# A change to a kernel

A Trainium2 kernel in raw Bass. Each change is traced through the code before it is run; then its result is given, and at the end why.

## The inputs

From the reference program:

~~~python
kernel_name = 'mk_conv_preact_d2_conv_nhwc256_r4_a4f553'
~~~

The reference program's inputs, by name, type and shape:

~~~text
x: float32 [8, 32, 32, 64]
L0_conv_wg: float32 [3, 3, 64]
L0_conv_wg1: float32 [3, 3, 64]
L0_conv_g_gamma: float32 [64]
L0_conv_g_beta: float32 [64]
L0_conv_g_mean: float32 [64]
L0_conv_g_var: float32 [64]
L0_conv_g1_gamma: float32 [64]
L0_conv_g1_beta: float32 [64]
L0_conv_g1_mean: float32 [64]
L0_conv_g1_var: float32 [64]
L0_conv_out_gamma: float32 [64]
L0_conv_out_beta: float32 [64]
L0_conv_out_mean: float32 [64]
L0_conv_out_var: float32 [64]
L1_conv_W: float32 [3, 3, 64, 64]
L1_conv_b: float32 [64]
~~~

## The kernel

This version passes the check below. Parts that the changes do not touch are left out, as marked.

~~~python
from contextlib import ExitStack
from concourse import mybir
B, H, W, C = 8, 32, 32, 64
TILES = 2
BT = B // TILES
N = W * C
HALF = N // 2
BANK = 512
CP = 4
CG = C // CP
PITCH = C + 2
ROWS = W + 2
STEPS = 5
DT = 0.2
BN_EPS, GN1_EPS, GN2_EPS = 1e-3, 1e-5, 1e-5
GROUPS = 32
PER_GROUP = H * W * (C // GROUPS)
PAIRS = W // 2
HP = H + 2
NCOEF = 7
# ... lines 21 to 44 stand in the diff
    ALU, ACT, AX = mybir.AluOpType, mybir.ActivationFunctionType, mybir.AxisListType
    jobs = job_table()
    job_no = {name: i for i, (name, _) in enumerate(jobs)}
# ... lines 48 to 52 left out
    with ExitStack() as ctx:
        def sb(name, shape, dt=f32):
            return ctx.enter_context(nc.sbuf_tensor(name, shape, dt))
        def sem(name):
            return ctx.enter_context(nc.semaphore(name))
        coef = sb("coef", [128, TILES, NCOEF, N])
        state = sb("state", [128, TILES, 2, ROWS, PITCH])
        ring = sb("ring", [128, RING, N])
        hi = sb("hi", [128, (PAIRS + 1) * BT * HP], f32r)
        lo = sb("lo", [128, (PAIRS + 1) * BT * HP], f32r)
        sobel_m = sb("sobel_m", [128, 4, 128], f32r)
# ... lines 64 to 66 left out
        smooth = sb("smooth", [128, CP, 32])
        diff = sb("diff", [128, CP, 32])
# ... lines 69 to 72 left out
        ones = sb("ones", [128, 128])
# ... lines 74 to 77 left out
        bn4o = sb("bn4o", [CP, 2, 2 * CG])
        bnp = sb("bnp", [128, 2, 2, CG])
        outp = sb("outp", [128, 5])
        outw = sb("outw", [128, 4])
        gsum = sb("gsum", [128, TILES, 4, GROUPS])
        rs_in = sb("rs_in", [128, GROUPS])
# ... lines 84 to 86 left out
        wred = sb("wred", [128, 8])
        stats = sb("stats", [128, BT, 6])
        mv = sb("mv", [128, TILES, BT, 2])
        minus16 = sb("minus16", [128, 1])
        gn2 = sb("gn2", [128, TILES, 6, BT])
# ... lines 92 to 99 stand in the diff
        wtern = coef[:, 1, 6, 18 * C:27 * C]
        sT = [state[:, t, 1, :, :].rearrange("p r q -> p (r q)")[:, 0:N] for t in range(TILES)]
        gT = [ring[:, 0, :], ring[:, 1, :]]
        gN = [coef[:, t, 6, :] for t in range(TILES)]
        g1N = sT
        def h_at(t, k, dw=0, dc=0, w0=0, w1=W):
            return state[:, t, k % 2, 1 + dw + w0:1 + dw + w1, 1 + dc:1 + dc + C]
        def wc(ap):
            return ap.rearrange("p (w c) -> p w c", c=C)
        def half(ap, h):
            return ap[:, h * HALF:(h + 1) * HALF]
        def slot_ap(name):
            return psum[:, slot_of[name], :]
        taps_in, bn_in, outp_in, wl_in = sem("taps_in"), sem("bn_in"), sem("outp_in"), sem("wl_in")
        x_loaded = [sem("x_loaded0"), sem("x_loaded1")]
        x_again = [sem("x_again0"), sem("x_again1")]
        out_stored = sem("out_stored")
        pe_job = sem("pe_job")
        slot_free = [sem(f"slot_free{q}") for q in range(SLOTS)]
        pool_step, dve_step, act_step = sem("pool_step"), sem("dve_step"), sem("act_step")
# ... lines 120 to 125 stand in the diff
        s_ready, s_hi, s_lo, s_halo = sem("s_ready"), sem("s_hi"), sem("s_lo"), sem("s_halo")
        s_reordered, den_const = sem("s_reordered"), sem("den_const")
        rs_asked, rs_given = sem("rs_asked"), sem("rs_given")
        bn4_ready, outw_ready = sem("bn4_ready"), sem("outw_ready")
        sobel_m_ready, dense_m_ready = sem("sobel_m_ready"), sem("dense_m_ready")
        c14_ready, u_ready, y_ready, sb_ready, d_ready, coef_ready = (sem(n) for n in (
            "c14_ready", "u_ready", "y_ready", "sb_ready", "d_ready", "coef_ready"))
        product, ring_free = sem("product"), sem("ring_free")
        halo_ready, s_scaled = sem("halo_ready"), sem("s_scaled")
        wabs_ready, kept_ready, alpha_ready, tern_ready = (sem(n) for n in (
            "wabs_ready", "kept_ready", "alpha_ready", "tern_ready"))
        mv_ready, q_ready, norm_ready, xn_ready, xh_ready, xl_ready = (sem(n) for n in (
            "mv_ready", "q_ready", "norm_ready", "xn_ready", "xh_ready", "xl_ready"))
        pads_ready, odd_ready, sum_ready = sem("pads_ready"), sem("odd_ready"), sem("sum_ready")
        def wait_job(eng, name):
            eng.wait_ge(pe_job, job_no[name] + 1)
        def wait_reader(eng, name):
            eng.wait_ge(slot_free[slot_of[name]], uses_before[name] + 1)
        def frees(ins, name):
            ins.then_inc(slot_free[slot_of[name]], 1)
# ... lines 146 to 162 stand in the diff
            for i, col in enumerate(out_cols):
                for k in range(2):
                    sp.dma_start(outp[64 * k:64 * k + 64, i:i + 1], col).then_inc(outp_in, 16)
            for t in range(TILES):
                sp.wait_ge(product, products_through(STEPS - 1, t) - products_of(STEPS - 1) + 1)
                sp.dma_start(coef[:, t, 1, :], x_nat[t]).then_inc(x_again[t], 16)
            for t in range(TILES):
                for h in range(2):
                    wait_reader(sp, f"tb_{t}_{h}")
                    sp.dma_start(half(out_nat[t], h), half(coef[:, t, 4, :], h)).then_inc(out_stored, 16)
            sp.wait_ge(out_stored, 16 * 2 * TILES)
        @blk.gpsimd
        def _(pool):
            steps = [0]
            def then(ins):
                steps[0] += 1
                ins.then_inc(pool_step, 1)
                pool.wait_ge(pool_step, steps[0])
# ... lines 181 to 185 left out
            nc.gpsimd.memset(minus16[:, :], -(2 * DT) ** 2).then_inc(den_const, 1)
            then(nc.gpsimd.memset(spread4[:, :, :], 0.0))
            select(spread4[:, :, :], [[-1, CP], [0, 32]], 0, 1, 1.0).then_inc(spread_ready, 1)
            then(nc.gpsimd.memset(block[:, :, :], 1.0))
            then(select(block[:, :, :], [[-32, CP], [0, 32]], 0, 1, 0.0, ALU.is_ge))
            then(select(block[:, :, :], [[32, CP], [0, 32]], 31, -1, 0.0, ALU.is_ge))
            then(nc.gpsimd.memset(near[:, :, :, :], 0.0))
# ... lines 193 to 199 stand in the diff
            then(select(smooth[:, :, :], [[-32, CP], [-1, 32]], 0, 1, 2.0))
            then(select(smooth[:, :, :], [[-32, CP], [-1, 32]], -1, 1, 1.0))
            then(select(smooth[:, :, :], [[-32, CP], [-1, 32]], 1, 1, 1.0))
            then(times_block(smooth[:, :, :]))
            then(select(smooth[:, :, :], [[-32, CP], [FAR, 32]], -1, 1, 2.0))
            select(smooth[:, :, :], [[-32, CP], [FAR, 32]], -30 - 31 * FAR, 1, 2.0).then_inc(sobel_src, 1)
            then(nc.gpsimd.memset(diff[:, :, :], 0.0))
            then(select(diff[:, :, :], [[-32, CP], [-1, 32]], -1, 1, 1.0))
            then(select(diff[:, :, :], [[-32, CP], [-1, 32]], 1, 1, -1.0))
            then(times_block(diff[:, :, :]))
# ... lines 210 to 215 stand in the diff
                part = pairavg[64 * k:64 * k + 64, :, :, :]
                then(select(part, [[0, 2], [-2, GROUPS], [0, 2]], 0, 1, 0.0, ALU.is_ge))
                select(part, [[0, 2], [2, GROUPS], [0, 2]], 1, -1, 0.0, ALU.is_ge).then_inc(pairavg_ready, 1)
                pool.wait_ge(pairavg_ready, k + 1)
            wait_job(pool, "gx_1_1")
            nc.gpsimd.memset(hi[:, :].bitcast(f32), 0.0).then_inc(pads_ready, 1)
            nc.gpsimd.memset(lo[:, :].bitcast(f32), 0.0).then_inc(pads_ready, 1)
        @blk.scalar
        def _(act):
            steps, asked = [0], [0]
            def then(ins):
                steps[0] += 1
                ins.then_inc(act_step, 1)
                act.wait_ge(act_step, steps[0])
            def copy(dst, src, func=ACT.Copy, **kw):
                return nc.scalar.activation(dst, src, func, **kw)
            def rsqrt_first(p, n):
                asked[0] += 1
                act.wait_ge(rs_asked, asked[0])
                then(copy(rs_ln[0:p, 0:n], rs_in[0:p, 0:n], ACT.Ln))
                copy(rs_y[0:p, 0:n], rs_ln[0:p, 0:n], ACT.Exp, scale=-0.5).then_inc(rs_given, 1)
            def square_of(t):
                act.wait_ge(xm_ready, t + 1)
                copy(wc(square), h_at(t, 0), ACT.Square).then_inc(sq_ready, 1)
            def wrap(t, k, done):
                s = state[:, t, k % 2, :, :]
                copy(s[:, 0, 1:1 + C], s[:, W, 1:1 + C]).then_inc(done, 1)
                copy(s[:, W + 1, 1:1 + C], s[:, 1, 1:1 + C]).then_inc(done, 1)
                copy(s[:, 1:1 + W, 0:1], s[:, 1:1 + W, C:C + 1]).then_inc(done, 1)
# ... lines 245 to 252 stand in the diff
                copy(sT[t].rearrange("p (g a w) -> p g a w", a=CP, w=W),
                     h_at(t, 0).rearrange("p w (a g) -> p g a w", g=CG)).then_inc(s_reordered, 1)
            def to_depthwise(t, h):
                wait_job(act, f"t2_{t}_1")
                frees(copy(half(sT[t], h), slot_ap(f"t2_{t}_{h}")), f"t2_{t}_{h}")
            def sobel_square(t, g, h):
                name = f"{('gy', 'gx')[g]}_{t}_{h}"
                wait_job(act, name)
                frees(copy(half(coef[:, t, g, :], h), slot_ap(name), ACT.Square, scale=0.5), name)
            def bn_relu(t, conv, h):
# ... lines 263 to 266 left out
                for j in range(CG // 2):
                    cg = h * (CG // 2) + j
                    ins = copy(gT[conv][:, cg * 128:cg * 128 + 128], slot_ap(name)[:, j * 128:j * 128 + 128],
# ... lines 270 to 277 left out
            def c14(t):
                wait_reader(act, f"gx_{t}_0")
                wait_reader(act, f"gx_{t}_1")
                copy(coef[:, t, 2, :], coef[:, t, 1, :], bias=1.0 + 2.0 * DT).then_inc(c14_ready, 1)
            def reciprocal_first(t):
                act.wait_ge(u_ready, t + 1)
                act.wait_ge(den_const, 1)
                then(copy(coef[:, t, 2, :], coef[:, t, 3, :], ACT.Ln, bias=minus16[:, 0:1]))
                copy(coef[:, t, 4, :], coef[:, t, 2, :], ACT.Exp, scale=-1.0).then_inc(y_ready, 1)
                act.wait_ge(y_ready, 2 * t + 1)
                copy(coef[:, t, 5, :], coef[:, t, 4, :], scale=-2.0 * DT).then_inc(y_ready, 1)
            def d_of(t):
                act.wait_ge(sb_ready, t + 1)
                copy(coef[:, t, 0, :], coef[:, t, 2, :], scale=-1.0, bias=1.0).then_inc(d_ready, 1)
                copy(coef[:, t, A0, :], coef[:, t, 2, :], scale=-2.0, bias=1.0).then_inc(d_ready, 1)
            nc.scalar.preload_act_table_set("natural_log_exp_and_others")
            for i, row in enumerate(bn_rows):
# ... lines 295 to 371 stand in the diff
                           bias=outw[:, 3:4]), f"th_{t}_{h}")
            def normalise(t):
                act.wait_ge(norm_ready, t + 1)
# ... lines 375 to 381 left out
            def to_odd_pairs(t):
# ... lines 383 to 386 left out
                for dst, src in ((hi, coef[:, t, 5, :]), (lo, coef[:, t, 6, :])):
# ... lines 388 to 391 left out
                    copy(d[0:64, BT:, 1:1 + H], s[64:128, :, :]).then_inc(odd_ready, 1)
                    copy(d[64:128, 0:PAIRS * BT, 1:1 + H], s[0:64, :, :]).then_inc(odd_ready, 1)
            def relu_dense(t, h):
                act.wait_ge(alpha_ready, 1)
                wait_job(act, f"cf_{t}_{h}")
                frees(copy(half(coef[:, t, 0, :], h), slot_ap(f"cf_{t}_{h}"), ACT.Relu, scale=wred[:, 7:8],
                           bias=outp[:, 4:5]), f"cf_{t}_{h}")
# ... lines 399 to 431 stand in the diff
            V = nc.vector
            def then(ins):
                steps[0] += 1
                ins.then_inc(dve_step, 1)
                dve.wait_ge(dve_step, steps[0])
            def signal(ins, done, value):
                ins.then_inc(done, 1)
                dve.wait_ge(done, value)
            def stt(out_ap, in0, scalar, in1, op0, op1):
                return V.scalar_tensor_tensor(out=out_ap, in0=in0, scalar=scalar, in1=in1, op0=op0, op1=op1)
            def leave(name):
                frees(V.memset(wred[:, 6:7], 0.0), name)
            def rsqrt(p, n, dst, ask):
# ... lines 445 to 456 left out
            def sum_x(t):
                dve.wait_ge(x_loaded[t], 16)
                V.tensor_reduce(gsum[:, t, 0, :], x_in[t].rearrange("p (w g c) -> p g w c", g=GROUPS, c=2),
                                AX.XY, ALU.add).then_inc(xsum_ready, 1)
            def centre(t):
                wait_job(dve, f"mean_{t}")
                ins = V.tensor_scalar(gsum[:, t, 1, :], slot_ap(f"mean_{t}")[:, 0:GROUPS], 1.0 / PER_GROUP, None,
# ... lines 464 to 468 left out
            def sum_squares(t):
                dve.wait_ge(sq_ready, t + 1)
                signal(V.tensor_reduce(gsum[:, t, 2, :], square.rearrange("p (w g c) -> p g w c", g=GROUPS, c=2),
                                       AX.XY, ALU.add), vsum_ready, t + 1)
            def scale_s(t):
                wait_job(dve, f"var_{t}")
                ask = V.tensor_scalar(rs_in[:, :], slot_ap(f"var_{t}")[:, 0:GROUPS], 1.0 / PER_GROUP, GN1_EPS,
                                      ALU.mult, ALU.add)
                rsqrt(128, GROUPS, gsum[:, t, 3, :], ask)
                s = grouped(h_at(t, 0))
                leave(f"var_{t}")
# ... lines 480 to 489 stand in the diff
            m4 = compact.rearrange("p (k g) w -> p k g w", g=CG)
            tv = taps[:, :].rearrange("p (k x g) -> p k x g", x=3, g=CG)
            def tap(d):
# ... lines 493 to 503 stand in the diff
                  V.tensor_scalar(rs_in[0:CP, 0:2 * CG], bn4[:, 3, :], BN_EPS, None, ALU.add))
            then(V.tensor_tensor(bn4w[:, 1, :], bn4w[:, 0, :], gamma, ALU.mult))
# ... lines 506 to 538 stand in the diff
                then(stt(c[3], c[2], -2.0, c[5], ALU.add, ALU.mult))
# ... lines 540 to 580 stand in the diff
                if n in sum_ends:
                    k, t = sum_ends[n]
                    wait_job(dve, f"acc_{k}_{t}_1")
                else:
# ... lines 585 to 590 stand in the diff
                signal(V.tensor_tensor(wc(ring[:, slot, :]), wc(coef[:, t, a, :]), h_at(t, k, dw, dc), ALU.mult),
                       product, made[0])
            def rest(t, k):
                old = h_at(t, k + 1)
                if k == 1:
                    dve.wait_ge(s_scaled, t + 1)
# ... lines 597 to 600 left out
            def total(t, k):
# ... lines 602 to 629 left out
            def second_norm(t):
# ... lines 631 to 636 left out
            def lower_half(t):
                dve.wait_ge(xh_ready, t + 1)
                signal(V.tensor_tensor(coef[:, t, 6, :], coef[:, t, 3, :], coef[:, t, 5, :], ALU.subtract),
                       xl_ready, t + 1)
            def output_sum(t):
                for h in range(2):
# ... lines 643 to 672 stand in the diff
            mm = nc.tensor.matmul
            def take(name):
# ... lines 675 to 677 left out
            def small(name, n, lhsT, rhs):
                mm(take(name)[:, 0:n], lhsT, rhs, start=True, stop=True).then_inc(pe_job, 1)
            def turns(name, blocks):
                dst = take(name)
                for j, src in enumerate(blocks):
                    ins = nc.tensor.transpose(dst[:, j * 128:j * 128 + 128], src, ident[:, :])
                ins.then_inc(pe_job, 1)
            def to_depthwise(t, h):
                pe.wait_ge(s_reordered, t + 1)
                turns(f"t2_{t}_{h}", [half(sT[t], h)[:, j * 128:j * 128 + 128] for j in range(CG // 2)])
            def sobel(t, g, h):
# ... lines 689 to 713 left out
            def depthwise(t, conv, h):
# ... lines 715 to 719 left out
                for j in range(CG // 2):
# ... lines 721 to 723 left out
                    for dy, o, i in ((1, slice(0, H), slice(0, H)), (0, slice(1, H), slice(0, H - 1)),
                                     (2, slice(0, H - 1), slice(1, H))):
                        ins = mm(to[:, :, o], taps_m[:, 48 * conv + 16 * dy + cg, :], src[:, :, i],
                                 start=(dy == 1), stop=(dy == 2))
                ins.then_inc(pe_job, 1)
            def back(t, conv, h):
                wait_reader(pe, f"cv_{t}_{conv}_{h}")
# ... lines 731 to 737 stand in the diff
                    pe.wait_ge(product, summed[0] + 1)
                    src = ring[:, summed[0] % RING, :]
                    summed[0] += 1
                    for q in range(4):
                        ins = mm(dst[q // 2][:, (q % 2) * BANK:(q % 2 + 1) * BANK], ident[:, :],
                                 src[:, q * BANK:(q + 1) * BANK], start=(i == 0), stop=(i == count - 1))
                        if i == count - 1 and q == 1:
# ... lines 745 to 750 stand in the diff
            def h_paired(t):
                for h in range(2):
                    wait_reader(pe, f"acc_{STEPS - 1}_{t}_{h}")
                    paired(t, "th", wc(coef[:, t, 3, :]), h)
            def x_paired(t):
                pe.wait_ge(x_again[t], 16)
                for h in range(2):
                    paired(t, "tx", wc(coef[:, t, 1, :]), h)
            def group_mean2(t):
                pe.wait_ge(mv_ready, t + 1)
                small(f"mean2_{t}", BT, pairavg[:, :, :, :].rearrange("p a b c -> p (a b c)"), mv[:, t, :, 0])
# ... lines 762 to 770 stand in the diff
                        to = dst[:, bank * BANK:(bank + 1) * BANK].rearrange("p (r h) -> p r h", h=H)
                        steps = [(b, dy, part) for b in range(2) for dy in range(3) for part in (hi, lo)]
                        for i, (b, dy, part) in enumerate(steps):
                            rows = part[:, :].rearrange("p (r h) -> p r h", h=HP)
                            ins = mm(to, dense_m[:, b, dy, :], rows[:, (j0 + b) * BT:(j0 + b + 4) * BT, dy:dy + H],
                                     start=(i == 0), stop=(i == len(steps) - 1))
                    ins.then_inc(pe_job, 1)
# ... lines 778 to 782 left out
            spreadm = spread4[:, :, :].rearrange("p a b -> p (a b)")
            pe.wait_ge(spread_ready, 1)
            pe.wait_ge(taps_in, 32)
            small("wtaps", 2 * 9 * CG, spreadm, taps4[:, :, :, :].rearrange("p a k g -> p (a k g)"))
# ... lines 787 to 794 stand in the diff
            small("mean_1", GROUPS, blockm, gsum[:, 1, 0, :])
            pe.wait_ge(ident_ready, 1)
            to_depthwise(0, 0)
            to_depthwise(0, 1)
            pe.wait_ge(sobel_m_ready, 4)
# ... lines 800 to 812 stand in the diff
            back(0, 0, 1)
            to_depthwise(1, 0)
            to_depthwise(1, 1)
            back(0, 1, 0)
            back(0, 1, 1)
            pe.wait_ge(kept_ready, 1)
# ... lines 819 to 851 stand in the diff
          "L0_conv_g_mean", "L0_conv_g1_mean", "L0_conv_g_var", "L0_conv_g1_var", "L0_conv_out_gamma",
          "L0_conv_out_beta", "L0_conv_out_mean", "L0_conv_out_var", "L1_conv_b", "L1_conv_W"]
# ... lines 854 to 870 left out
~~~

## The check

Each version is built for the chip and then run in the instruction-level simulator with its race detector on. The run must end, and the outputs must be finite and agree with the reference within bounds. A version can fail by a data race, a semaphore race, a deadlock, NaN or inf, wrong values, a read of memory that it has not written, or a refusal by the build. The simulator fills memory that was never written with NaN and refuses most reads of bytes that still belong to an earlier tile.

## Change 1, to the kernel above

~~~diff
--- before.py
+++ after.py
@@ -21,24 +21,26 @@
 A0, AE, FS, AXM, AXP, AYM, AYP = 1, 3, 0, 6, 4, 2, 5
 RING = 3
 SLOTS = 4
+ORDER = [(0, 0), (1, 0), (0, 1), (2, 0), (1, 1), (3, 0), (2, 1), (4, 0), (3, 1), (4, 1)]
 FAR = 200
 def job_table():
-    early = ["wtaps", "mean_0", "bnrow", "var_0", "mean_1", "t2_0_0", "t2_0_1",
-             "gy_0_0", "gy_0_1", "gx_0_0", "gx_0_1", "wsum", "var_1",
-             "cv_0_0_0", "cv_0_0_1", "cv_0_1_0", "bk_0_0_0", "cv_0_1_1", "bk_0_0_1", "t2_1_0", "t2_1_1",
+    early = ["wtaps", "mean_0", "var_0", "mean_1", "t2_0_0", "t2_0_1",
+             "gy_0_0", "gy_0_1", "gx_0_0", "gx_0_1", "bnrow", "var_1",
+             "cv_0_0_0", "cv_0_0_1", "wsum", "cv_0_1_0", "bk_0_0_0", "cv_0_1_1", "bk_0_0_1", "t2_1_0", "t2_1_1",
              "bk_0_1_0", "bk_0_1_1", "alpha",
-             "cv_1_0_0", "cv_1_0_1", "cv_1_1_0", "bk_1_0_0", "cv_1_1_1", "bk_1_0_1", "bk_1_1_0",
-             "gy_1_0", "gy_1_1", "bk_1_1_1", "gx_1_0", "gx_1_1"]
+             "cv_1_0_0", "cv_1_0_1", "gy_1_0", "gy_1_1", "gx_1_0", "gx_1_1",
+             "cv_1_1_0", "bk_1_0_0", "cv_1_1_1", "bk_1_0_1", "bk_1_1_0", "bk_1_1_1"]
     jobs = [(name, i % SLOTS) for i, name in enumerate(early)]
     def halves(name, t):
         return [(f"{name}_{t}_{h}", 2 * t + h) for h in range(2)]
-    for k in range(STEPS):
-        for t in range(TILES):
-            if (k, t) == (STEPS - 1, 1):
-                jobs += halves("th", 0) + halves("tx", 0)
-            jobs += [(f"acc_{k}_{t}_{h}", 2 * t + h) for h in range(2)]
-    jobs += [("mean2_0", 0)] + halves("th", 1) + halves("tx", 1) + [("var2_0", 1), ("mean2_1", 2)]
-    jobs += halves("cf", 0) + [("var2_1", 3)] + halves("tb", 0) + halves("cf", 1) + halves("tb", 1)
+    for k, t in ORDER:
+        if (k, t) == (STEPS - 2, 1):
+            jobs += halves("th", 0) + halves("tx", 0)
+        if (k, t) == (STEPS - 1, 1):
+            jobs += [("mean2_0", 0), ("var2_0", 1)]
+        jobs += [(f"acc_{k}_{t}_{h}", 2 * t + h) for h in range(2)]
+    jobs += [("cf_0_0", 0)] + halves("th", 1) + halves("tx", 1) + [("cf_0_1", 1)]
+    jobs += [("mean2_1", 2), ("var2_1", 3)] + halves("tb", 0) + halves("cf", 1) + halves("tb", 1)
     return jobs
 def network(nc, x, wg, wg1, bn_rows, out_cols, conv_w, out):
     f32, f32r, i32 = mybir.dt.float32, mybir.dt.float32r, mybir.dt.int32
@@ -92,8 +94,7 @@
         psum = ctx.enter_context(nc.psum_tensor("psum", [128, SLOTS, HALF], f32))
         x_in = [ring[:, t, :] for t in range(TILES)]
         square = ring[:, 2, :]
-        scratch = ring[:, 2, :]
-        compact = coef[:, 0, 0:2, :].rearrange("p a n -> p (a n)")[:, 0:96 * 32].rearrange("p (m w) -> p m w", w=32)
+        compact = coef[:, 0, 5:7, :].rearrange("p a n -> p (a n)")[:, 0:96 * 32].rearrange("p (m w) -> p m w", w=32)
         taps_m = coef[:, 1, 0:6, :].rearrange("p a n -> p (a n)").rearrange("p (m n) -> p m n", n=128)
         wl = coef[:, 1, 6, 0:9 * C]
         wabs = coef[:, 1, 6, 9 * C:18 * C]
@@ -120,6 +121,7 @@
         spread_ready, near_ready, ident_ready, sobel_src = (sem(n) for n in (
             "spread_ready", "near_ready", "ident_ready", "sobel_src"))
         ones_ready, pairavg_ready, zero_ready = sem("ones_ready"), sem("pairavg_ready"), sem("zero_ready")
+        first_zeros = sem("first_zeros")
         compact_ready, taps_m_ready = sem("compact_ready"), sem("taps_m_ready")
         xsum_ready, xm_ready, sq_ready, vsum_ready = (sem(n) for n in (
             "xsum_ready", "xm_ready", "sq_ready", "vsum_ready"))
@@ -146,17 +148,19 @@
         def products_of(k):
             return 4 if k == 0 else 5
         def products_through(k, t):
-            return TILES * sum(products_of(kk) for kk in range(k)) + products_of(k) * (t + 1)
+            return sum(products_of(kk) for kk, _ in ORDER[:ORDER.index((k, t)) + 1])
+        def states_through(k, t):
+            return sum(kk < STEPS - 1 for kk, _ in ORDER[:ORDER.index((k, t)) + 1])
         x_nat = x.rearrange("(t b) h w c -> t (b h) (w c)", t=TILES)
         out_nat = out.rearrange("(t b) h w c -> t (b h) (w c)", t=TILES)
         blk = ctx.enter_context(nc.Block())
         @blk.sync
         def _(sp):
+            sp.dma_start(x_in[0], x_nat[0]).then_inc(x_loaded[0], 16)
             for conv, src in enumerate((wg, wg1)):
                 sp.dma_start(taps4[:, conv, :, :],
                              src.rearrange("y x (a g) -> a (y x) g", g=CG)).then_inc(taps_in, 16)
-            for t in range(TILES):
-                sp.dma_start(x_in[t], x_nat[t]).then_inc(x_loaded[t], 16)
+            sp.dma_start(x_in[1], x_nat[1]).then_inc(x_loaded[1], 16)
             for k in range(2):
                 sp.dma_start(wl[64 * k:64 * k + 64, :].rearrange("i (k o) -> i k o", o=C),
                              conv_w.rearrange("y x i o -> i (y x) o")).then_inc(wl_in, 16)
@@ -193,7 +197,6 @@
             for d in range(3):
                 then(select(near[:, d, :, :], [[-32, CP], [-1, 32]], 1 - d, 1, 1.0))
                 times_block(near[:, d, :, :]).then_inc(near_ready, 1)
-            nc.gpsimd.memset(coef[:, 1, 0:6, :].rearrange("p a n -> p (a n)"), 0.0).then_inc(zero_ready, 1)
             then(nc.gpsimd.memset(ident[:, :], 0.0))
             select(ident[:, :], [[-1, 128]], 0, 1, 1.0).then_inc(ident_ready, 1)
             then(nc.gpsimd.memset(smooth[:, :, :], 0.0))
@@ -210,6 +213,7 @@
             then(select(diff[:, :, :], [[0, CP], [1, 32]], 0, 0, 0.0, ALU.is_gt))
             select(diff[:, :, :], [[0, CP], [-1, 32]], 31, 0, 0.0, ALU.is_gt).then_inc(sobel_src, 1)
             nc.gpsimd.memset(ones[:, :], 1.0).then_inc(ones_ready, 1)
+            nc.gpsimd.memset(coef[:, 1, 3:6, :].rearrange("p a n -> p (a n)"), 0.0).then_inc(zero_ready, 1)
             nc.gpsimd.memset(dense_m[:, :, :, :].bitcast(f32), 0.0).then_inc(zero_ready, 1)
             then(nc.gpsimd.memset(pairavg[:, :, :, :], 0.25))
             for k in range(2):
@@ -245,8 +249,7 @@
                 copy(s[:, 1:1 + W, C + 1:C + 2], s[:, 1:1 + W, 1:2]).then_inc(done, 1)
             def split_hi(t):
                 act.wait_ge(s_ready, t + 1)
-                if t:
-                    wait_job(act, "gx_0_1")
+                wait_job(act, "gx_0_1")
                 copy(wc(hi[:, 0:N]), h_at(t, 0)).then_inc(s_hi, 1)
             def reorder(t):
                 act.wait_ge(s_ready, t + 1)
@@ -295,77 +298,76 @@
                 act.dma_start(bn4[:, i // 2, (i % 2) * CG:(i % 2 + 1) * CG], row).then_inc(bn_in, 16)
             wait_job(act, "wtaps")
             frees(copy(taps[:, :], slot_ap("wtaps")[:, 0:2 * 9 * CG]), "wtaps")
+            square_of(0)
+            act.wait_ge(sobel_src, 2)
+            for i, (m, scale) in enumerate(((smooth, 1.0), (smooth, -1.0), (diff, 1.0), (diff, 2.0))):
+                copy(sobel_m[:, i, :], m[:, :, :].rearrange("p a b -> p (a b)"), scale=scale)\
+                    .then_inc(sobel_m_ready, 1)
+            rsqrt_first(128, GROUPS)
+            reorder(0)
+            to_depthwise(0, 0)
+            to_depthwise(0, 1)
+            square_of(1)
             rsqrt_first(CP, 2 * CG)
-            square_of(0)
-            act.wait_ge(compact_ready, 1)
-            act.wait_ge(zero_ready, 1)
-            for conv in range(2):
+            def expand(conv):
+                act.wait_ge(compact_ready, 1)
+                act.wait_ge((first_zeros, zero_ready)[conv], 1)
                 for q in range(CP):
                     p = slice(32 * q, 32 * q + 32)
                     m = slice(48 * conv, 48 * conv + 48)
                     copy(taps_m[p, m, 32 * q:32 * q + 32], compact[p, m, :]).then_inc(taps_m_ready, 1)
-                if conv == 0:
-                    rsqrt_first(128, GROUPS)
-                    wait_job(act, "bnrow")
-                    frees(copy(bnp[:, :, :, :].rearrange("p a b c -> p (a b c)"), slot_ap("bnrow")[:, 0:4 * CG]),
-                          "bnrow")
-            act.wait_ge(sobel_src, 2)
-            for i, (m, scale) in enumerate(((smooth, 1.0), (smooth, -1.0), (diff, 1.0), (diff, 2.0))):
-                copy(sobel_m[:, i, :], m[:, :, :].rearrange("p a b -> p (a b)"), scale=scale)\
-                    .then_inc(sobel_m_ready, 1)
-            reorder(0)
-            split_hi(0)
-            wrap(0, 0, s_halo)
-            to_depthwise(0, 0)
-            to_depthwise(0, 1)
+            expand(0)
+            sobel_square(0, 0, 0)
+            sobel_square(0, 0, 1)
+            rsqrt_first(128, GROUPS)
+            rsqrt_first(128, 1)
+            sobel_square(0, 1, 0)
+            sobel_square(0, 1, 1)
+            c14(0)
+            wait_job(act, "bnrow")
+            frees(copy(bnp[:, :, :, :].rearrange("p a b c -> p (a b c)"), slot_ap("bnrow")[:, 0:4 * CG]), "bnrow")
+            wait_reader(act, "bnrow")
+            expand(1)
+            act.wait_ge(taps_m_ready, 2 * CP)
+            reciprocal_first(0)
+            split_hi(1)
+            bn_relu(0, 0, 0)
+            bn_relu(0, 0, 1)
+            reorder(1)
             act.wait_ge(wl_in, 32)
             copy(wabs, wl, ACT.Abs, accum_out=wred[:, 0:1]).then_inc(wabs_ready, 1)
-            act.wait_ge(vsum_ready, 1)
-            square_of(1)
-            for g in range(2):
-                for h in range(2):
-                    sobel_square(0, g, h)
-            rsqrt_first(128, GROUPS)
-            c14(0)
-            wait_reader(act, "bnrow")
-            bn_relu(0, 0, 0)
-            reorder(1)
-            split_hi(1)
-            reciprocal_first(0)
-            bn_relu(0, 0, 1)
+            wrap(0, 0, s_halo)
             bn_relu(0, 1, 0)
             to_natural(0, 0, 0)
             bn_relu(0, 1, 1)
             to_natural(0, 0, 1)
+            d_of(0)
             to_depthwise(1, 0)
             to_depthwise(1, 1)
-            wrap(1, 0, s_halo)
-            d_of(0)
             to_natural(0, 1, 0)
             to_natural(0, 1, 1)
+            wrap(1, 0, s_halo)
+            bn_relu(1, 0, 0)
+            bn_relu(1, 0, 1)
+            for g in range(2):
+                for h in range(2):
+                    sobel_square(1, g, h)
+            c14(1)
             act.wait_ge(tern_ready, 1)
             act.wait_ge(zero_ready, 2)
             tern = wtern.rearrange("p (y x o) -> p y x o", y=3, x=3)
             for b, k, m, dx in ((0, 0, 0, 0), (0, 1, 0, 1), (0, 1, 1, 0), (1, 0, 0, 2), (1, 0, 1, 1), (1, 1, 1, 2)):
                 copy(dense_m[64 * k:64 * k + 64, b, :, 64 * m:64 * m + 64], tern[64 * k:64 * k + 64, :, dx, :])\
                     .then_inc(dense_m_ready, 1)
-            bn_relu(1, 0, 0)
-            bn_relu(1, 0, 1)
             bn_relu(1, 1, 0)
             act.wait_ge(dense_m_ready, 6)
             to_natural(1, 0, 0)
             bn_relu(1, 1, 1)
             to_natural(1, 0, 1)
             to_natural(1, 1, 0)
-            sobel_square(1, 0, 0)
-            sobel_square(1, 0, 1)
             to_natural(1, 1, 1)
-            sobel_square(1, 1, 0)
-            sobel_square(1, 1, 1)
-            c14(1)
             reciprocal_first(1)
             d_of(1)
-            rsqrt_first(128, 1)
             def relu_bn_out(t, h):
                 wait_job(act, f"th_{t}_{h}")
                 frees(copy(half(coef[:, t, 0, :], h), slot_ap(f"th_{t}_{h}"), ACT.Relu, scale=outw[:, 2:3],
@@ -399,33 +401,34 @@
             def take_out(t, h):
                 wait_job(act, f"tb_{t}_{h}")
                 frees(copy(half(coef[:, t, 4, :], h), slot_ap(f"tb_{t}_{h}")), f"tb_{t}_{h}")
-            for k in range(STEPS - 1):
-                for t in range(TILES):
-                    if k == 0:
-                        act.wait_ge(product, products_through(0, t))
-                        copy(h_at(t, 0), h_at(t, 0), scale=1.0 + DT).then_inc(s_scaled, 1)
+            for k, t in ORDER[:-1]:
+                if k == 0:
+                    act.wait_ge(product, products_through(0, t))
+                    copy(h_at(t, 0), h_at(t, 0), scale=1.0 + DT).then_inc(s_scaled, 1)
+                if k < STEPS - 1:
+                    if k == STEPS - 2 and t == 1:
+                        act.wait_ge(outw_ready, 1)
+                        relu_bn_out(0, 0)
+                        relu_bn_out(0, 1)
                     wait_reader(act, f"acc_{k}_{t}_0")
                     wait_reader(act, f"acc_{k}_{t}_1")
                     wrap(t, k + 1, halo_ready)
-            act.wait_ge(outw_ready, 1)
-            for h in range(2):
-                relu_bn_out(0, h)
-            for h in range(2):
-                relu_bn_out(1, h)
             rsqrt_first(128, BT)
             normalise(0)
             to_odd_pairs(0)
+            relu_dense(0, 0)
+            relu_bn_out(1, 0)
+            relu_bn_out(1, 1)
+            relu_dense(0, 1)
             rsqrt_first(128, BT)
             normalise(1)
-            for h in range(2):
-                relu_dense(0, h)
+            take_out(0, 0)
+            take_out(0, 1)
             to_odd_pairs(1)
-            for h in range(2):
-                take_out(0, h)
-            for h in range(2):
-                relu_dense(1, h)
-            for h in range(2):
-                take_out(1, h)
+            relu_dense(1, 0)
+            relu_dense(1, 1)
+            take_out(1, 0)
+            take_out(1, 1)
         @blk.vector
         def _(dve):
             steps, asked = [0], [0]
@@ -480,10 +483,10 @@
                 signal(V.tensor_tensor(s, s, over_w(gsum[:, t, 3, :]), ALU.mult), s_ready, t + 1)
             def split_lo(t):
                 dve.wait_ge(s_hi, t + 1)
-                if t:
-                    wait_job(dve, "gx_0_1")
                 signal(V.tensor_tensor(wc(lo[:, 0:N]), h_at(t, 0), wc(hi[:, 0:N].bitcast(f32)), ALU.subtract),
                        s_lo, t + 1)
+            V.memset(coef[:, 1, 0:3, :].rearrange("p a n -> p (a n)"), 0.0).then_inc(first_zeros, 1)
+            sum_x(0)
             dve.wait_ge(near_ready, 3)
             then(V.tensor_reduce(tapmask[:, :, :], near[:, :, :, :].rearrange("p d a w -> p d w a"), AX.X, ALU.add))
             wait_reader(dve, "wtaps")
@@ -493,11 +496,16 @@
                 return tv[:, :, d, :].unsqueeze(3).broadcast_to([128, 6, CG, 32])
             def mask(d):
                 return tapmask[:, d, :].unsqueeze(1).unsqueeze(1).broadcast_to([128, 6, CG, 32])
+            centre(0)
             then(V.tensor_tensor(m4, tap(1), mask(1), ALU.mult))
+            sum_squares(0)
+            sum_x(1)
+            scale_s(0)
+            signal(V.tensor_copy(wc(hi[:, 0:N]), h_at(0, 0)), s_hi, 1)
+            split_lo(0)
+            centre(1)
             then(V.copy_predicated(m4, mask(0).bitcast(i32), tap(0)))
-            sum_x(0)
             signal(V.copy_predicated(m4, mask(2).bitcast(i32), tap(2)), compact_ready, 1)
-            centre(0)
             dve.wait_ge(bn_in, 16 * 8)
             gamma, beta, mean = bn4[:, 0, :], bn4[:, 1, :], bn4[:, 2, :]
             rsqrt(CP, 2 * CG, bn4w[:, 0, :],
@@ -506,33 +514,35 @@
             then(V.tensor_tensor(bn4w[:, 2, :], bn4w[:, 1, :], mean, ALU.mult))
             then(V.tensor_tensor(bn4w[:, 2, :], beta, bn4w[:, 2, :], ALU.subtract))
             signal(V.tensor_scalar(bn4o[:, :, :], bn4w[:, 1:3, :], DT, None, ALU.mult), bn4_ready, 1)
-            sum_squares(0)
-            sum_x(1)
-            scale_s(0)
-            centre(1)
-            split_lo(0)
             sum_squares(1)
-            wait_job(dve, "wsum")
-            ins = V.tensor_scalar(wred[:, 1:2], slot_ap("wsum")[:, 0:1], 1.0 / (2 * 9 * C * C), 0.7, ALU.mult,
-                                  ALU.mult)
-            frees(ins, "wsum")
-            wait_reader(dve, "wsum")
-            then(V.tensor_scalar(wred[:, 2:3], wred[:, 1:2], -1.0, None, ALU.mult))
-            then(V.tensor_scalar(wtern, wabs, wred[:, 1:2], None, ALU.is_gt))
-            then(V.tensor_reduce(wred[:, 4:5], wtern, AX.X, ALU.add))
-            then(V.tensor_tensor(wtern, wtern, wabs, ALU.mult))
-            signal(V.tensor_reduce(wred[:, 3:4], wtern, AX.X, ALU.add), kept_ready, 1)
-            then(V.tensor_scalar(wabs, wl, wred[:, 1:2], None, ALU.is_ge))
-            then(V.tensor_scalar(wl, wl, wred[:, 2:3], None, ALU.is_le))
-            signal(V.tensor_tensor(wtern, wabs, wl, ALU.subtract), tern_ready, 1)
             scale_s(1)
-            def coefficients(t):
+            dve.wait_ge(outp_in, 16 * 10)
+            rsqrt(128, 1, outw[:, 0:1], V.tensor_scalar(rs_in[:, 0:1], outp[:, 3:4], BN_EPS, None, ALU.add))
+            then(V.tensor_tensor(outw[:, 2:3], outw[:, 0:1], outp[:, 0:1], ALU.mult))
+            then(V.tensor_tensor(outw[:, 1:2], outw[:, 2:3], outp[:, 2:3], ALU.mult))
+            signal(V.tensor_tensor(outw[:, 3:4], outp[:, 1:2], outw[:, 1:2], ALU.subtract), outw_ready, 1)
+            def ternary():
+                wait_job(dve, "wsum")
+                ins = V.tensor_scalar(wred[:, 1:2], slot_ap("wsum")[:, 0:1], 1.0 / (2 * 9 * C * C), 0.7, ALU.mult,
+                                      ALU.mult)
+                frees(ins, "wsum")
+                wait_reader(dve, "wsum")
+                then(V.tensor_scalar(wred[:, 2:3], wred[:, 1:2], -1.0, None, ALU.mult))
+                then(V.tensor_scalar(wtern, wabs, wred[:, 1:2], None, ALU.is_gt))
+                then(V.tensor_reduce(wred[:, 4:5], wtern, AX.X, ALU.add))
+                then(V.tensor_tensor(wtern, wtern, wabs, ALU.mult))
+                signal(V.tensor_reduce(wred[:, 3:4], wtern, AX.X, ALU.add), kept_ready, 1)
+                then(V.tensor_scalar(wabs, wl, wred[:, 1:2], None, ALU.is_ge))
+                then(V.tensor_scalar(wl, wl, wred[:, 2:3], None, ALU.is_le))
+                signal(V.tensor_tensor(wtern, wabs, wl, ALU.subtract), tern_ready, 1)
+            def denominator(t):
+                dve.wait_ge(c14_ready, t + 1)
+                if t:
+                    wait_job(dve, "cv_1_1_1")
+                signal(stt(coef[:, t, 3, :], coef[:, t, 0, :], 1.0 + 2 * DT, coef[:, t, 2, :], ALU.add, ALU.mult),
+                       u_ready, t + 1)
+            def diffusivities(t):
                 c = [coef[:, t, i, :] for i in range(NCOEF)]
-                s = h_at(t, 0)
-                dve.wait_ge(c14_ready, t + 1)
-                signal(stt(c[3], c[0], 1.0 + 2 * DT, c[2], ALU.add, ALU.mult), u_ready, t + 1)
-                if t == 0:
-                    split_lo(1)
                 dve.wait_ge(y_ready, 2 * t + 1)
                 then(stt(c[2], c[3], -(2 * DT) ** 2, c[4], ALU.add, ALU.mult))
                 dve.wait_ge(y_ready, 2 * t + 2)
@@ -540,41 +550,36 @@
                 then(stt(c[4], c[1], 1.0, c[3], ALU.add, ALU.mult))
                 then(stt(c[5], c[0], 1.0, c[3], ALU.add, ALU.mult))
                 signal(V.tensor_tensor(c[2], c[4], c[5], ALU.add), sb_ready, t + 1)
+            def divergence(t):
                 for h in range(2):
                     wait_reader(dve, f"bk_{t}_0_{h}")
                     wait_reader(dve, f"bk_{t}_1_{h}")
-                g, g1, e, e1 = wc(gN[t]), wc(g1N[t]), wc(c[3]), wc(scratch)
+                g, g1, e, e1 = wc(gN[t]), wc(g1N[t]), wc(coef[:, t, 3, :]), wc(coef[:, t, 2, :])
                 V.tensor_tensor(e[:, 1:W - 1, :], g[:, 0:W - 2, :], g[:, 2:W, :], ALU.subtract)
                 V.tensor_tensor(e[:, 0, :], g[:, W - 1, :], g[:, 1, :], ALU.subtract)
                 then(V.tensor_tensor(e[:, W - 1, :], g[:, W - 2, :], g[:, 0, :], ALU.subtract))
+                dve.wait_ge(d_ready, 2 * t + 2)
                 V.tensor_tensor(e1[:, :, 1:C - 1], g1[:, :, 0:C - 2], g1[:, :, 2:C], ALU.subtract)
                 V.tensor_tensor(e1[:, :, 0:1], g1[:, :, C - 1:C], g1[:, :, 1:2], ALU.subtract)
                 then(V.tensor_tensor(e1[:, :, C - 1:C], g1[:, :, C - 2:C - 1], g1[:, :, 0:1], ALU.subtract))
-                then(V.tensor_tensor(c[3], c[3], scratch, ALU.add))
-                dve.wait_ge(d_ready, 2 * t + 2)
+                then(V.tensor_tensor(coef[:, t, 3, :], coef[:, t, 3, :], coef[:, t, 2, :], ALU.add))
+            def over_channels(t):
+                c = [coef[:, t, i, :] for i in range(NCOEF)]
                 then(stt(c[AE], c[3], -1.0, c[0], ALU.mult, ALU.mult))
-                then(stt(scratch, c[A0], 1.0 + DT, c[AE], ALU.mult, ALU.add))
                 then(V.tensor_tensor(g1N[t], g1N[t], c[0], ALU.mult))
                 then(V.tensor_tensor(c[AYM], c[5], g1N[t], ALU.subtract))
                 then(V.tensor_tensor(c[AYP], c[5], g1N[t], ALU.add))
-                then(stt(h_at(t, 1), wc(scratch), DT, s, ALU.add, ALU.mult))
                 then(V.tensor_tensor(c[6], c[6], c[0], ALU.mult))
+            def first_centre(t):
+                c = [coef[:, t, i, :] for i in range(NCOEF)]
+                s = h_at(t, 0)
+                then(stt(h_at(t, 1), wc(c[AE]), -1.0, s, ALU.add, ALU.mult))
                 then(stt(wc(c[FS]), wc(c[0]), 2 * DT, s, ALU.mult, ALU.mult))
+                then(stt(h_at(t, 1), wc(c[FS]), (2.0 + 2 * DT) / (2 * DT), h_at(t, 1), ALU.mult, ALU.add))
+            def over_columns(t):
+                c = [coef[:, t, i, :] for i in range(NCOEF)]
                 then(V.tensor_tensor(c[AXP], c[4], c[6], ALU.add))
-                signal(stt(c[AXM], c[6], -2.0, c[AXP], ALU.mult, ALU.add), coef_ready, t + 1)
-            coefficients(0)
-            wait_job(dve, "alpha")
-            then(V.reciprocal(wred[:, 5:6], slot_ap("alpha")[:, 1:2]))
-            ins = V.tensor_tensor(wred[:, 7:8], slot_ap("alpha")[:, 0:1], wred[:, 5:6], ALU.mult)
-            ins.then_inc(alpha_ready, 1)
-            dve.wait_ge(alpha_ready, 1)
-            leave("alpha")
-            coefficients(1)
-            dve.wait_ge(outp_in, 16 * 10)
-            rsqrt(128, 1, outw[:, 0:1], V.tensor_scalar(rs_in[:, 0:1], outp[:, 3:4], BN_EPS, None, ALU.add))
-            then(V.tensor_tensor(outw[:, 2:3], outw[:, 0:1], outp[:, 0:1], ALU.mult))
-            then(V.tensor_tensor(outw[:, 1:2], outw[:, 2:3], outp[:, 2:3], ALU.mult))
-            signal(V.tensor_tensor(outw[:, 3:4], outp[:, 1:2], outw[:, 1:2], ALU.subtract), outw_ready, 1)
+                then(stt(c[AXM], c[6], -2.0, c[AXP], ALU.mult, ALU.add))
             made = [0]
             sum_ends = {products_through(k, t): (k, t) for k in range(STEPS) for t in range(TILES)}
             def wait_summed(n):
@@ -585,6 +590,8 @@
                     dve.wait_ge(ring_free, n - sum(end < n for end in sum_ends))
             def multiply(t, k, a, dw, dc):
                 slot = made[0] % RING
+                if (k, t) == ORDER[0]:
+                    wait_job(dve, "bk_1_1_1")
                 if made[0] >= RING:
                     wait_summed(made[0] - RING + 1)
                 made[0] += 1
@@ -643,30 +650,59 @@
                     wait_reader(dve, f"cf_{t}_{h}")
                     signal(V.tensor_tensor(half(coef[:, t, 3, :], h), half(coef[:, t, 0, :], h),
                                            half(coef[:, t, 2, :], h), ALU.add), sum_ready, 2 * t + h + 1)
-            before = None
-            for k in range(STEPS):
+            def step(k, t, before=None, then_do=()):
+                if k == 0:
+                    dve.wait_ge(s_halo, 4 * (t + 1))
+                else:
+                    dve.wait_ge(halo_ready, 4 * states_through(k - 1, t))
+                rest(t, k)
                 terms = [(AYM, 0, -1), (AYP, 0, 1), (AXM, -1, 0), (AXP, 1, 0)] + [(AE, 0, 0)] * (k > 0)
-                for t in range(TILES):
-                    if k == 0:
-                        dve.wait_ge(s_halo, 4 * (t + 1))
-                    else:
-                        dve.wait_ge(halo_ready, 4 * (TILES * (k - 1) + t + 1))
-                    rest(t, k)
-                    for i, (a, dw, dc) in enumerate(terms):
-                        multiply(t, k, a, dw, dc)
-                        if i == 0 and before:
-                            total(*before)
-                    before = (t, k)
+                for i, (a, dw, dc) in enumerate(terms):
+                    multiply(t, k, a, dw, dc)
+                    if i == 0 and before:
+                        total(*before)
+                    for at, what in then_do:
+                        if at == i:
+                            what()
+            denominator(0)
+            split_lo(1)
+            diffusivities(0)
+            ternary()
+            divergence(0)
+            over_channels(0)
+            wait_job(dve, "alpha")
+            then(V.reciprocal(wred[:, 5:6], slot_ap("alpha")[:, 1:2]))
+            ins = V.tensor_tensor(wred[:, 7:8], slot_ap("alpha")[:, 0:1], wred[:, 5:6], ALU.mult)
+            ins.then_inc(alpha_ready, 1)
+            dve.wait_ge(alpha_ready, 1)
+            leave("alpha")
+            first_centre(0)
+            denominator(1)
+            over_columns(0)
+            diffusivities(1)
+            step(0, 0)
+            divergence(1)
+            total(0, 0)
+            over_channels(1)
+            step(1, 0)
+            first_centre(1)
+            total(0, 1)
+            over_columns(1)
+            step(0, 1)
+            before = (1, 0)
+            for k, t in ORDER[3:-1]:
+                step(k, t, before)
+                before = (t, k)
             residual(0)
             total(*before)
             spread(0)
+            step(STEPS - 1, 1, None, ((0, lambda: second_norm(0)), (3, lambda: lower_half(0))))
+            total(1, STEPS - 1)
             residual(1)
-            second_norm(0)
+            output_sum(0)
             spread(1)
-            lower_half(0)
             second_norm(1)
             lower_half(1)
-            output_sum(0)
             output_sum(1)
         @blk.tensor
         def _(pe):
@@ -731,7 +767,7 @@
                 turns(f"bk_{t}_{conv}_{h}",
                       [gT[conv][:, cg * 128:cg * 128 + 128] for cg in range(h * (CG // 2), (h + 1) * (CG // 2))])
             summed = [0]
-            def sum_products(t, k):
+            def sum_products(t, k, between=()):
                 dst = [take(f"acc_{k}_{t}_{h}") for h in range(2)]
                 count = products_of(k)
                 for i in range(count):
@@ -745,6 +781,9 @@
                             ins.then_inc(pe_job, 1)
                     if i < count - 1:
                         ins.then_inc(ring_free, 1)
+                    for at, what in between:
+                        if at == i:
+                            what()
                 ins.then_inc(pe_job, 1)
             def paired(t, name, src, h):
                 turns(f"{name}_{t}_{h}", [src[:, 2 * j:2 * j + 2, :] for j in range(h * 8, h * 8 + 8)])
@@ -762,9 +801,9 @@
             def group_var2(t):
                 pe.wait_ge(q_ready, t + 1)
                 small(f"var2_{t}", BT, pairavg[:, :, :, :].rearrange("p a b c -> p (a b c)"), gn2[:, t, 2, :])
-            def dense(t):
+            def dense(t, halves):
                 pe.wait_ge(odd_ready, 4 * (t + 1))
-                for h in range(2):
+                for h in halves:
                     dst = take(f"cf_{t}_{h}")
                     for bank in range(2):
                         j0 = 4 * (2 * h + bank)
@@ -787,8 +826,6 @@
             pe.wait_ge(near_ready, 1)
             pe.wait_ge(xsum_ready, 1)
             small("mean_0", GROUPS, blockm, gsum[:, 0, 0, :])
-            pe.wait_ge(bn4_ready, 1)
-            small("bnrow", 4 * CG, spreadm, bn4o[:, :, :].rearrange("p a g -> p (a g)"))
             pe.wait_ge(vsum_ready, 1)
             small("var_0", GROUPS, blockm, gsum[:, 0, 2, :])
             pe.wait_ge(xsum_ready, 2)
@@ -800,13 +837,15 @@
             for g in range(2):
                 for h in range(2):
                     sobel(0, g, h)
-            pe.wait_ge(ones_ready, 1)
-            pe.wait_ge(wabs_ready, 1)
-            small("wsum", 1, ones[:, :], wred[:, 0:1])
+            pe.wait_ge(bn4_ready, 1)
+            small("bnrow", 4 * CG, spreadm, bn4o[:, :, :].rearrange("p a g -> p (a g)"))
             pe.wait_ge(vsum_ready, 2)
             small("var_1", GROUPS, blockm, gsum[:, 1, 2, :])
             depthwise(0, 0, 0)
             depthwise(0, 0, 1)
+            pe.wait_ge(ones_ready, 1)
+            pe.wait_ge(wabs_ready, 1)
+            small("wsum", 1, ones[:, :], wred[:, 0:1])
             depthwise(0, 1, 0)
             back(0, 0, 0)
             depthwise(0, 1, 1)
@@ -819,33 +858,32 @@
             small("alpha", 2, ones[:, :], wred[:, 3:5])
             depthwise(1, 0, 0)
             depthwise(1, 0, 1)
+            for g in range(2):
+                for h in range(2):
+                    sobel(1, g, h)
             depthwise(1, 1, 0)
             back(1, 0, 0)
             depthwise(1, 1, 1)
             back(1, 0, 1)
             back(1, 1, 0)
-            sobel(1, 0, 0)
-            sobel(1, 0, 1)
             back(1, 1, 1)
-            sobel(1, 1, 0)
-            sobel(1, 1, 1)
-            for k in range(STEPS):
-                for t in range(TILES):
-                    if (k, t) == (STEPS - 1, 1):
-                        h_paired(0)
-                        x_paired(0)
+            for k, t in ORDER:
+                if (k, t) == (STEPS - 2, 1):
+                    sum_products(t, k, ((1, lambda: h_paired(0)), (3, lambda: x_paired(0))))
+                    pe.wait_ge(pairavg_ready, 2)
+                    group_mean2(0)
+                    group_var2(0)
+                else:
                     sum_products(t, k)
-            pe.wait_ge(pairavg_ready, 2)
-            group_mean2(0)
+            pe.wait_ge(dense_m_ready, 6)
+            dense(0, (0,))
             h_paired(1)
             x_paired(1)
-            group_var2(0)
+            dense(0, (1,))
             group_mean2(1)
-            pe.wait_ge(dense_m_ready, 6)
-            dense(0)
             group_var2(1)
             out_natural(0)
-            dense(1)
+            dense(1, (0, 1))
             out_natural(1)
     return nc
 _NAMES = ["x", "L0_conv_wg", "L0_conv_wg1", "L0_conv_g_gamma", "L0_conv_g1_gamma", "L0_conv_g_beta", "L0_conv_g1_beta",
~~~

### Trace

1. Hunks in order.
- `ORDER`, `job_table`: the PSUM slot of each job and its number in `pe_job`.
- `compact` moves to `coef[:,0,5:7]`; `scratch` (ring[2]) is dropped.
- `first_zeros` semaphore; `products_through` and `states_through` go by `ORDER`.
- sp: x0 is loaded first.
- Pool: zeroes only `coef[:,1,3:6]`, later.
- Act: `split_hi` always waits gx_0_1; reordered prologue, step loop and tail.
- DVE: zeroes `coef[:,1,0:3]`, makes hi for tile 0, splits `coefficients` into parts, new step order.
- PE: matching reorder, with `between` callbacks and `dense(t, halves)`.

2. Do early jobs match PE order? Slots by i%4: wtaps0 mean_0 1 var_0 2 mean_1 3 t2_0 0,1 gy_0 2,3 gx_0 0,1 bnrow2 var_1 3 cv_0_0 0,1 wsum2 cv_0_1_0 3 bk_0_0_0 0 cv_0_1_1 1 bk_0_0_1 2 t2_1 3,0 bk_0_1 1,2 alpha3 cv_1_0 0,1 gy_1 2,3 gx_1 0,1 cv_1_1_0 2 bk_1_0_0 3 cv_1_1_1 0 bk_1_0_1 1 bk_1_1 2,3. PE issues exactly this sequence (`back(0,0,1)`, `to_depthwise(1,*)`, `back(0,1,*)`, alpha, and so on). It matches.

3. Late jobs. PE handles (3,1) by `sum_products(t, k, ((1, h_paired(0)), (3, x_paired(0))))`. Both run before i=4, where the acc increments fire, so the order is th_0, tx_0, acc_3_1, then mean2_0, var2_0, acc_4_1, as in the table. The tail cf_0_0, th_1, tx_1, cf_0_1, mean2_1, var2_1, tb_0, cf_1, tb_1 matches too.

4. `taps_m` shares memory with tile 1's coefficients. Conv 0 uses m 0..47, 48*128=6144 elements = coef[1,0:3]; conv 1 uses coef[1,3:6]. DVE zeroes the first part, Pool the second, and `act.wait_ge((first_zeros, zero_ready)[conv], 1)` guards each. Pool increments `zero_ready` twice in succession, the second for `dense_m`. Can the second meet the wait for 1? Each Q7 core does N before N+1, and completion needs all eight cores, so the first increment is the coef one.

5. `sobel_square(1,...)` now runs before the conv 1 depthwise jobs. It writes coef[1,0] and [1,1] after gy_1/gx_1 jobs, which follow cv_1_0_1; PE matmuls complete in program order, so conv 0 taps are finished. `c14(1)` writes coef[1,2], same region. `denominator(1)` writes coef[1,3] after `wait_job(dve, "cv_1_1_1")`. `reciprocal_first(1)` writes 4 and 5 after `to_natural(1,1,1)`, which reads a job past cv_1_1_1. Closed.

6. `compact` at coef[0,5] and half of [0,6]: 3072 elements. First overwriter is `reciprocal_first(0)` on coef[0,5], preceded by `act.wait_ge(taps_m_ready, 2 * CP)`, 8 copies done. gN[0] in [0,6] is later on the same queue. `sobel_square(0)` writes 0 and 1, now free of compact.

7. The removed `act.wait_ge(vsum_ready, 1)` before `square_of(1)`: may ring[2] be overwritten while `sum_squares(0)` reads? Act first passes `rsqrt_first(128, GROUPS)`, whose `rs_asked` 1 comes from `scale_s(0)`, after the signalled `sum_squares(0)`. Closed. ring[0], ring[1] as gT: `square_of(1)` waits xm_ready 2 before any `bn_relu`.

8. hi for tile 0 is now `signal(V.tensor_copy(...), s_hi, 1)`. Two engines increment s_hi: act's comes after `s_ready` 2, later on DVE. `split_lo(1)` lost its gx_0_1 wait, but s_hi 2 carries act's `wait_job(act, "gx_0_1")`. f32r output on DVE already exists in lo.

9. rsqrt handshakes. Act: 128xG, CPx2CG, 128xG, 128x1, BT, BT. DVE: scale_s(0), bn, scale_s(1), outw, second_norm(0), second_norm(1). Same order.

10. Prologue deadlock? DVE `scale_s(1)` needs var_1, after bnrow (slot 2, gy_0_0 squared by act; bn4_ready given) and in slot 3 (gy_0_1 squared). Act is then in `rsqrt_first` number 3; gx squares come after, and PE already had slots 0, 1 for gx from `to_depthwise(0,*)`. wsum needs wabs, after `bn_relu(0,0,*)`, whose jobs precede wsum. bk_0_0_1 needs slot 2 freed by `ternary`, after `split_lo(1)` and `diffusivities(0)`; their inputs come from act's `split_hi(1)` and `reciprocal_first(0)`, earlier. gy_1_1 needs alpha freed, after `divergence(0)`, whose bk_0 readers and `d_of(0)` precede on act. No cycle. Whether the omitted lines of `sobel` wait on `s_halo`, whose tile 0 wrap moved behind gx_0_1, cannot be read; its visible source is hi/lo, which has no halo.

11. Split formula. A0 = 2*c0-1 by `d_of`. Old centre: ((2c0-1)(1+DT)+AE+DT)s = (c0(2+2DT)-1+AE)s. New: (AE-1)s plus 2DT*c0*s*(2+2DT)/(2DT): equal. `over_channels` uses c0 for c6 before `FS` overwrites it; g1N's last read precedes `h_at(t,1)`. e1 now lands on coef 2 after `d_ready` 2t+2, so act's reads of it are done.

12. First trips. ring slots 0,1 hold gT; the first multiply waits `bk_1_1_1`. That needs no product, only act's `bn_relu` and `to_natural`. step(0,0) products 1..4; act waits 4, scales, wraps after total(0,0): halo 4. step(1,0) waits 4*1; products to 9; total(0,1) gives halo 8. step(0,1) to 13; act waits 4+5+4=13. step(2,0) waits halo 8, then total(1,0) gives 12; step(1,1) waits 12 and s_scaled 2. No wait points forward.

13. Step (3,1): multiply 0, total(0,4), then the rest. PE pauses after i=1 for acc_4_0 readers: total(0,4) precedes product 1 on DVE. `ring_free` for i=1 is given before the callback, enough for product 4. x_paired waits th freed by act's `relu_bn_out(0,*)`, placed before act's wait on acc_3_1, and `x_again`, released by the first product of (4,0), after `rest(0,4)`. Final product follows. Closed.

14. Step (4,1): `second_norm(0)` after product 0 needs mean2_0/var2_0, issued by PE before acc_4_1 in slots 0,1 freed by `residual(0)`. `lower_half(0)` needs `normalise(0)`, next on act after the wrap of (3,1), itself after total(1,3). `relu_dense(0,0)` needs cf_0_0 after acc_4_1, then th_1: no cycle. `output_sum(0)` waits cf_0_1, which act reads after th_1; tb_0 follows before `take_out(0,*)`. `to_odd_pairs(1)` comes after tb_0's jobs, past cf_0_1, so hi/lo are free.

15. Weighing: no visible access lacks an order, no count is off, and the algebra holds. The riskiest new access is act's `sobel_square(1)` into the tap buffer during conv 1, closed by the job order gy_1 after cv_1_0_1 and the 3/3 split of `taps_m`. Unprinted waits inside `sobel` and `residual` leave a small doubt. The forecast is that it passes.

Verdict before the run: it passes the check (chance of passing: 88 in 100).

### Result

The version passed the check.

## Why change 1 passed

A near version deadlocked:

~~~text
DeadlockException: Deadlock detected!
simulate(): machine quiescent with 38 timeline(s) still parked — deadlock:
  core 0 I-1442: parked on SemWait { wait: SyncWait { sync_type: semaphore, id: 113, ant_name: Some("slot_free3"), wait_mode: sem_ge_imm, wait_value: Some(6), wait_reg: None }, receive_overhead_ns: 29 }
  core 0 I-169: parked on SemWait { wait: SyncWait { sync_type: semaphore, id: 109, ant_name: Some("pe_job"), wait_mode: sem_ge_imm, wait_value: Some(30), wait_reg: None }, receive_overhead_ns: 35 }
~~~

From that version to this one:

~~~diff
--- before.py
+++ after.py
@@ -671,4 +671,10 @@
             divergence(0)
             over_channels(0)
+            wait_job(dve, "alpha")
+            then(V.reciprocal(wred[:, 5:6], slot_ap("alpha")[:, 1:2]))
+            ins = V.tensor_tensor(wred[:, 7:8], slot_ap("alpha")[:, 0:1], wred[:, 5:6], ALU.mult)
+            ins.then_inc(alpha_ready, 1)
+            dve.wait_ge(alpha_ready, 1)
+            leave("alpha")
             first_centre(0)
             denominator(1)
@@ -678,10 +684,4 @@
             divergence(1)
             total(0, 0)
-            wait_job(dve, "alpha")
-            then(V.reciprocal(wred[:, 5:6], slot_ap("alpha")[:, 1:2]))
-            ins = V.tensor_tensor(wred[:, 7:8], slot_ap("alpha")[:, 0:1], wred[:, 5:6], ALU.mult)
-            ins.then_inc(alpha_ready, 1)
-            dve.wait_ge(alpha_ready, 1)
-            leave("alpha")
             over_channels(1)
             step(1, 0)
~~~

The fragile place is the tile 1 Sobel work, which `job_table` now puts right after `cv_1_0_1`. `gy_1_1` is job 27 in slot 3, and the previous user of that slot is `alpha`, job 23 and the slot's sixth use. PE therefore needs `slot_free3` at 6 before it can start `gy_1_1`, and only DVE's `leave("alpha")` supplies the sixth increment.

In the passing order, DVE reads and leaves alpha after `over_channels(0)` and before `denominator(1)`. `denominator(1)` waits `c14_ready` at 2. Act gives that in `c14(1)`, after four `sobel_square(1, g, h)` calls that need `gy_1_1` and the gx jobs.

The near version moved the alpha block behind `total(0, 0)`, hence behind `denominator(1)`. DVE then waited for c14, Act for `gy_1_1`, and PE for alpha's slot: a closed cycle. The message names `slot_free3` at 6, which fits PE's wait for `gy_1_1`. Its `pe_job` at 30 is `gx_1_1` (job 29 plus 1), likely Pool's `wait_job(pool, "gx_1_1")`, a bystander. DVE's and Act's waits are not among the two printed.

The deciding rule comes from the code: a slot's next job needs its last reader's increment, and each engine's waits hold in program order.

On a chip. No chip run of this version is shown, and a pass in the simulator leaves that open.

The trace in hindsight. The forecast was right. Step 10 decided it: "gy_1_1 needs alpha freed, after `divergence(0)`" names the edge that the near version broke. It did not say that the block must also precede `denominator(1)`.

Step 12 is false in part: `bk_1_1_1` needs "only act's `bn_relu` and `to_natural`". It is job 35, behind `gy_1_1` in PE order, so it also needs DVE's `leave("alpha")`, and Act's `sobel_square(1, ...)` reads free slots for it. The near version had placed that leave behind this wait too.

The pass settles, for this simulator run, the doubts about left-out waits inside `sobel` (step 10) and `residual` (step 15).

To carry over. When jobs that share rotating PSUM slots are reordered, find the engine that frees each slot's previous user, and check that nothing it waits for ahead of that release depends on the slot's next job.
